# A change to a kernel

A Trainium2 kernel in Tile. Each change is traced through the code before it is run; then its result is given, and at the end why.

## The inputs

From the reference program:

~~~python
kernel_name = 'mk_adj_preln_d2_adj_512_aa432c'
def setup_inputs(seed: int = 0):
    np.random.seed(seed)
    _w = jnp.asarray
    def _rec_inputs():
        import jax
        import jax.numpy as jnp
        _gk = jax.random.key(seed)
        x = -0.0003929 + 0.9999 * jax.random.normal(jax.random.fold_in(_gk, 1), (32, 512, 512), jnp.float32)
        _w = (1.0 + jnp.arange(512, dtype=jnp.float32)) ** -0.5
        _w = _w / _w.mean()
        _pij = jnp.clip(0.03125 * _w[:, None] * _w[None, :], 0.0, 1.0)
        _a = jax.random.uniform(jax.random.fold_in(_gk, 2), (32, 512, 512)) < _pij
        _a = jnp.logical_or(_a, jnp.eye(512, dtype=bool))
        _af = _a.astype(jnp.float32)
        _af = _af * jax.random.uniform(jax.random.fold_in(_gk, 3), (32, 512, 512), jnp.float32, 0.05, 1)
        adj = _af
        _nm = jnp.ones((32, 512), dtype=bool)
        nodemask = jnp.where(_nm, 1.0, 0.0).astype(jnp.float32)
        return x, adj, nodemask
    x, adj, nodemask = _rec_inputs()
    def _L0_gnn_setup():
        import jax, jax.numpy as jnp
        import numpy as np
        EPS = 1e-06
        key = jax.random.key(seed)
        k1, k2, k3 = jax.random.split(key, 3)
        B, N, F, O = (8, 4096, 512, 512)
        x = jax.random.normal(k1, (B, N, F), dtype=jnp.float32)
        adj = jax.random.uniform(k2, (B, N, N), dtype=jnp.float32)
        W = jax.random.normal(k3, (O, 2 * F), dtype=jnp.float32) * (1.0 / np.sqrt(2 * F))
        return {'x': x, 'adj': adj, 'W': W}
    _L0_gnn_all = _L0_gnn_setup()
    _L0_gnn_in = {k: v for k, v in _L0_gnn_all.items() if k in ('W', )}
    del _L0_gnn_all
    def _L1_gnn_setup():
        import jax, jax.numpy as jnp
        import numpy as np
        B, N, IN_DIM, ATT_DIM = (2, 8192, 512, 512)
        key = jax.random.key(seed)
        k1, k2, k3, k4 = jax.random.split(key, 4)
        X = jax.random.normal(k1, (B, N, IN_DIM), dtype=jnp.float32)
        adj = jax.random.uniform(k2, (B, N, N), dtype=jnp.float32)
        mask = jnp.ones((B, N), dtype=jnp.float32)
        Wqk = jax.random.normal(k3, (IN_DIM, 2 * ATT_DIM), dtype=jnp.float32) / np.sqrt(IN_DIM)
        Wv = jax.random.normal(k4, (IN_DIM, IN_DIM), dtype=jnp.float32) / np.sqrt(IN_DIM)
        return {'X': X, 'adj': adj, 'mask': mask, 'Wqk': Wqk, 'Wv': Wv}
    _L1_gnn_all = _L1_gnn_setup()
    _L1_gnn_in = {k: v for k, v in _L1_gnn_all.items() if k in ('Wqk', 'Wv', )}
    del _L1_gnn_all
    return {
        "x": x,
        "adj": adj,
        "nodemask": nodemask,
        "L0_gnn_W": _L0_gnn_in["W"],
        "L1_gnn_Wqk": _L1_gnn_in["Wqk"],
        "L1_gnn_Wv": _L1_gnn_in["Wv"],
    }
~~~

## The kernel

This version passes the check below.

~~~python
import math
from contextlib import ExitStack
import concourse.bass as bass
import concourse.tile as tile
from concourse import mybir
from concourse.bass import ts
from concourse.masks import make_identity
from concourse._compat import with_exitstack
from concourse.bass_isa import ReduceOp
F32 = mybir.dt.float32
AF = mybir.ActivationFunctionType
ALU = mybir.AluOpType
AX = mybir.AxisListType
P = 128
DEG_EPS = 1e-6
LN_EPS = 1e-5
@with_exitstack
def kernel_body(
    ctx: ExitStack,
    tc: tile.TileContext,
    x: bass.AP,
    adj: bass.AP,
    nodemask: bass.AP,
    w0: bass.AP,
    wqk: bass.AP,
    wv: bass.AP,
    out: bass.AP,
):
    nc = tc.nc
    B, N, F = x.shape
    C = N // P
    H = F // 2
    Q = 4
    R = 32
    assert N == F == 512 and w0.shape[0] == F and wv.shape[1] == F
    scale = 1.0 / math.sqrt(wqk.shape[1] // 2)
    const = ctx.enter_context(tc.tile_pool(name="const", bufs=1))
    big = ctx.enter_context(tc.tile_pool(name="big", bufs=1))
    small = ctx.enter_context(tc.tile_pool(name="small", bufs=2))
    dram = ctx.enter_context(tc.tile_pool(name="dram", bufs=2, space=bass.MemoryType.DRAM))
    ps_m = ctx.enter_context(tc.tile_pool(name="ps_m", bufs=8, space=bass.MemoryType.PSUM))
    LEFT = {1: 0, 2: 1, 3: 2, 4: 3, 5: 4, 6: 5, 7: 6}
    RIGHT = {1: 0, 2: 2, 3: 3, 4: 1, 5: 4, 6: 5, 7: 6}
    def slots(tag, bufs, name, pool=None):
        return (pool or big).tile([P, 7, 2, H], F32, tag=tag, bufs=bufs, name=name)
    def block(name):
        return big.tile([P, 2, H], F32, tag="tmp", bufs=5, name=name)
    def mm_tile(name):
        return ps_m.tile([P, 2, H], F32, tag="m", name=name)
    def add(o, a, b):
        nc.vector.tensor_tensor(o, a, b, op=ALU.add)
    def sub(o, a, b):
        nc.vector.tensor_tensor(o, a, b, op=ALU.subtract)
    def copy(o, i):
        nc.scalar.activation(o, i, AF.Copy)
    def left_sums(t):
        def s(i):
            return t[:, i, :, :]
        return [
            lambda: add(s(4), s(2), s(3)), lambda: sub(s(6), s(0), s(2)),
            lambda: sub(s(5), s(4), s(0)), lambda: sub(s(2), s(1), s(5)),
        ]
    def right_sums(t):
        def s(i):
            return t[:, i, :, :]
        return [
            lambda: sub(s(4), s(1), s(0)), lambda: sub(s(6), s(3), s(1)),
            lambda: sub(s(5), s(3), s(4)), lambda: sub(s(1), s(2), s(5)),
        ]
    def both(f, g):
        return lambda: (f(), g())
    def product(name, terms, place, finish):
        def m(k, p, first):
            n = 0
            for lt, rt in terms:
                for rc in range(2):
                    for dk in range(2):
                        nc.tensor.matmul(
                            p[:, rc, :],
                            lt[:, LEFT[k], dk, ts(rc, P)],
                            rt[:, RIGHT[k], dk, :],
                            start=first and n == 0,
                            stop=True,
                            skip_group_check=True,
                        )
                        n += 1
                yield
        pp = mm_tile(f"pp_{name}")
        yield from m(1, pp, True)
        c11 = place(0, 0)
        copy(c11, pp)
        pr = mm_tile(f"pr_{name}")
        yield from m(2, pr, True)
        finish(0, 0, c11, pr, c11)
        yield from m(6, pp, False)
        c12 = place(0, 1)
        copy(c12, pp)
        pq = mm_tile(f"pq_{name}")
        yield from m(5, pq, True)
        m5 = block(f"m5_{name}")
        copy(m5, pq)
        yield from m(7, pp, False)
        c22 = place(1, 1)
        copy(c22, pp)
        finish(1, 1, c22, m5, c22)
        yield from m(3, pq, False)
        finish(0, 1, c12, pq, c12)
        yield from m(4, pp, False)
        finish(1, 0, None, pp, None)
    def run(order, products, plan):
        for n, k in enumerate(order):
            p = products[k]
            if p is not None:
                next(p)
            for f in plan.get(n, []):
                f()
            if p is not None and k not in order[n + 1:]:
                assert next(p, "end") == "end"
    PAIR = [0, 0, 1, 0, 1, 0, 1, 0, 1, 0, 1, 0, 1, 1]
    SINGLE = [0] * 14
    def by_rows(src):
        t = src.rearrange("(q c r) f -> q r c f", q=Q, c=C)
        return [t[q] for q in range(Q)]
    def load_rows(t, src):
        for q, rows in enumerate(by_rows(src)):
            nc.sync.dma_start(out=t[q * R:(q + 1) * R, :, :], in_=rows)
    def half_rows(src, h, name):
        t = big.tile([P, 2, 512], F32, tag="n", bufs=3, name=name)
        for q, rows in enumerate(by_rows(src)):
            nc.sync.dma_start(out=t[q * R:(q + 1) * R, :, :], in_=rows[:, 2 * h:2 * h + 2, :])
        return t
    def exchange(src, name, t=None, queue=None):
        if t is None:
            t = big.tile([P, 8, P], F32, tag="s", bufs=2, name=name)
        for q in range(Q):
            (queue or nc.sync).dma_start(out=t[q * R:(q + 1) * R, :, :], in_=src[:, :, ts(q, P)].rearrange("k r j -> r k j"))
        return t
    def turn(t, h, dst):
        o = dst[:, 2 * h:2 * h + 2, :, :].rearrange("p a b (k r) -> p k (a b) r", r=R)
        nc.vector.transpose(o, t.rearrange("p k (c r) -> p k c r", r=R))
    mhalf = const.tile([P, C], F32, name="mhalf")
    nc.vector.memset(mhalf, -0.5)
    identity = const.tile([P, P], F32, name="identity")
    make_identity(nc, identity)
    X, HT, AT, DEG, Y, H1M, H1T, U, V, W = ({} for _ in range(10))
    def load_x(b):
        X[b] = big.tile([P, C, 512], F32, tag="x", bufs=2, name=f"x_{b}")
        load_rows(X[b], x[b])
    def norm_tiles(name):
        mv = small.tile([P, C, 2], F32, tag=f"mv{name[0]}", name=f"mv{name}")
        rstd = small.tile([P, C], F32, tag=f"rstd{name[0]}", name=f"rstd{name}")
        nmr = small.tile([P, C], F32, tag=f"nmr{name[0]}", name=f"nmr{name}")
        return mv, rstd, nmr
    def statistics(src, t, c, name):
        st = small.tile([P, 6], F32, tag="st", bufs=4, name=f"st{name}_{c}")
        nc.vector.bn_stats(st, src)
        nc.vector.bn_aggr(t[0][:, c, :], st)
    def variance(t):
        mv, rstd, nmr = t
        nc.vector.tensor_scalar(rstd, mv[:, :, 1], LN_EPS, None, op0=ALU.add)
        nc.gpsimd.tensor_tensor(rstd, rstd, mhalf, op=ALU.pow)
    def shift(t):
        mv, rstd, nmr = t
        nc.vector.scalar_tensor_tensor(nmr, mv[:, :, 0], -1.0, rstd, op0=ALU.mult, op1=ALU.mult)
    def normalize(o, i, t, c):
        nc.scalar.activation(o, i, AF.Relu, scale=t[1][:, c:c + 1], bias=t[2][:, c:c + 1])
    def scratch(tag, name):
        return dram.tile([C, P, 512], F32, tag=tag, name=name)
    def halves(d):
        return d.rearrange("(h c) (q r) j -> h (c q) r j", h=2, q=Q)
    class Turned:
        def __init__(self, tag, b, bufs, held):
            self.d = scratch(f"d{tag}", f"d{tag}_{b}")
            self.tag, self.b, self.bufs, self.held = tag, b, bufs, held
            self.s = {}
        def read(self, h):
            self.s[h] = exchange(halves(self.d)[h], f"s{self.tag}_{self.b}_{h}")
        def turn(self, h):
            if h == 0:
                self.held[self.b] = slots(self.tag, self.bufs, f"{self.tag}_{self.b}")
            turn(self.s.pop(h), h, self.held[self.b])
        def sums(self, i):
            left_sums(self.held[self.b])[i]()
    class FrontH:
        def __init__(self, b):
            self.b = b
            self.to = Turned("hT", b, 1, HT)
            self.t = norm_tiles(f"0_{b}")
            self.n = {}
        def load(self, h):
            self.n[h] = half_rows(x[self.b], h, f"n_{self.b}_{h}")
        def stats(self, c):
            statistics(self.n[c // 2][:, c % 2, :], self.t, c, f"0_{self.b}")
        def write(self, c):
            v = self.n[c // 2][:, c % 2, :]
            normalize(v, v, self.t, c)
            nc.sync.dma_start(out=self.to.d[c], in_=v)
    class FrontA:
        def __init__(self, b):
            self.b = b
            self.to = Turned("aT", b, 2, AT)
            DEG[b] = small.tile([P, C], F32, tag="deg", bufs=4, name=f"deg_{b}")
            self.rdeg = small.tile([P, C], F32, tag="rdeg", name=f"rdeg_{b}")
            self.n = {}
        def load(self, h):
            self.n[h] = half_rows(adj[self.b], h, f"a_{self.b}_{h}")
        def sum(self, c):
            v = self.n[c // 2][:, c % 2, :]
            nc.scalar.activation(v, v, AF.Copy, accum_out=DEG[self.b][:, c:c + 1])
        def degrees(self, h):
            v = DEG[self.b][:, 2 * h:2 * h + 2]
            nc.vector.tensor_scalar(v, v, DEG_EPS, None, op0=ALU.max)
            nc.vector.reciprocal(self.rdeg[:, 2 * h:2 * h + 2], v)
        def write(self, c):
            v = self.n[c // 2][:, c % 2, :]
            nc.scalar.activation(v, v, AF.Copy, scale=self.rdeg[:, c:c + 1])
            nc.sync.dma_start(out=self.to.d[c], in_=v)
    class FrontH1:
        def __init__(self, b):
            self.b = b
            self.to = Turned("h1T", b, 1, H1T)
            self.t = norm_tiles(f"1_{b}")
        def stats(self, c):
            statistics(X[self.b][:, c, :], self.t, c, f"1_{self.b}")
        def rows(self, c):
            return H1M[self.b][:, 2 * (c // 2):2 * (c // 2) + 2, c % 2, :]
        def write(self, c):
            if c == 0:
                H1M[self.b] = slots("h1m", 1, f"h1m_{self.b}")
            normalize(self.rows(c), X[self.b][:, c, :].rearrange("p (a f) -> p a f", a=2), self.t, c)
            nc.sync.dma_start(out=self.to.d[c].rearrange("p (a f) -> p a f", a=2), in_=self.rows(c))
        def mask(self, c):
            nc.scalar.activation(self.rows(c), self.rows(c), AF.Copy, scale=mraw[:, c, self.b:self.b + 1])
        def sums(self, i):
            right_sums(H1M[self.b])[i]()
    def into(t):
        def finish(r, c, o, p, s):
            if s is None:
                copy(t[:, 2 * r + c, :, :], p)
            else:
                add(o, p, s)
        return (lambda r, c: t[:, 2 * r + c, :, :]), finish
    def layer0_y(b):
        y = Y[b] = slots("y", 1, f"y_{b}")
        place, finish = into(y)
        def end(r, c, o, p, s):
            finish(r, c, o, p, s)
            t = right_sums(y)
            if (r, c) == (0, 1):
                for f in t[:3]:
                    f()
            elif (r, c) == (1, 0):
                t[3]()
        return product(f"y_{b}", [(HT[b], w2R)], place, end)
    def layer0_out(b):
        def place(r, c):
            return block(f"o_{b}_{r}{c}")
        def finish(r, c, o, p, s):
            dst = X[b][:, 2 * r:2 * r + 2, ts(c, H)]
            if s is not None:
                add(o, p, s)
                p = o
            nc.vector.scalar_tensor_tensor(dst, p, 0.0, dst, op0=ALU.max, op1=ALU.add)
        return product(f"o_{b}", [(HT[b], w1R), (AT[b], Y[b])], place, finish)
    def layer1_u(b):
        u = U[b] = big.tile([P, 4, 2, H], F32, tag="u", bufs=1, name=f"u_{b}")
        return product(f"u_{b}", [(AT[b], H1M[b])], *into(u))
    def layer1_t(b):
        acc = W[b] = small.tile([P, 2, C], F32, tag="acc", name=f"acc_{b}")
        def place(r, c):
            return block(f"t_{b}_{r}{c}")
        def finish(r, c, o, p, s):
            if s is None:
                o = place(r, c)
            else:
                add(o, p, s)
                p = o
            for rc in range(2):
                nc.vector.scalar_tensor_tensor(
                    o[:, rc, :], p[:, rc, :], 1.0, U[b][:, 2 * r + c, rc, :],
                    op0=ALU.mult, op1=ALU.mult,
                    accum_out=acc[:, c, 2 * r + rc:2 * r + rc + 1],
                )
        return product(f"t_{b}", [(H1T[b], mR)], place, finish)
    def layer1_v(b):
        v = V[b] = big.tile([P, 4, 2, H], F32, tag="v", bufs=1, name=f"v_{b}")
        return product(f"v_{b}", [(H1T[b], vR)], *into(v))
    class Softmax:
        def __init__(self, b):
            self.b = b
            self.w = small.tile([P, C], F32, tag="w", name=f"w_{b}")
            self.e = small.tile([P, C], F32, tag="e", name=f"e_{b}")
            self.sm = small.tile([P, C], F32, tag="sm", name=f"sm_{b}")
            for n in ("top", "gtop", "ntop", "es", "gs", "rs"):
                setattr(self, n, small.tile([P, 1], F32, tag=n, name=f"{n}_{b}"))
        def scores(self):
            acc, w = W.pop(self.b), self.w
            add(w, acc[:, 0, :], acc[:, 1, :])
            nc.vector.tensor_tensor(w, w, DEG[self.b], op=ALU.mult)
            nc.vector.tensor_tensor(w, w, mcol[:, :, self.b], op=ALU.mult)
            nc.vector.tensor_reduce(self.top, w, AX.X, ALU.max)
        def maximum(self):
            nc.gpsimd.partition_all_reduce(self.gtop, self.top, channels=P, reduce_op=ReduceOp.max)
        def exponents(self):
            nc.vector.tensor_scalar(self.ntop, self.gtop, -1.0, None, op0=ALU.mult)
            nc.scalar.activation(self.e, self.w, AF.Exp, bias=self.ntop)
        def row_sum(self):
            nc.vector.tensor_reduce(self.es, self.e, AX.X, ALU.add)
            nc.gpsimd.partition_all_reduce(self.gs, self.es, channels=P, reduce_op=ReduceOp.add)
        def weights(self):
            nc.vector.reciprocal(self.rs, self.gs)
            nc.vector.tensor_scalar(self.sm, self.e, self.rs, None, op0=ALU.mult)
        def apply(self, c):
            o = X[self.b][:, c, :].rearrange("p (a f) -> p a f", a=2)
            nc.vector.scalar_tensor_tensor(
                o, V[self.b][:, 2 * (c // 2):2 * (c // 2) + 2, c % 2, :], self.sm[:, c:c + 1], o,
                op0=ALU.mult, op1=ALU.add,
            )
        def store(self, h):
            for q, dst in enumerate(by_rows(out[self.b])):
                nc.sync.dma_start(
                    out=dst[:, 2 * h:2 * h + 2, :], in_=X[self.b][q * R:(q + 1) * R, 2 * h:2 * h + 2, :]
                )
    w1R, w2R, mR, vR = (slots(n, 1, n, const) for n in ("w1R", "w2R", "mR", "vR"))
    def weight_source(src):
        return src.rearrange("(k r) j -> k r j", r=R)
    def turn_right(t, h, k, dst):
        nc.vector.transpose(
            dst[:, 2 * k + h, :, :].rearrange("p b (k r) -> p k b r", r=R),
            t[:, :, ts(k, 2 * R)].rearrange("p k (c r) -> p k c r", r=R),
        )
    def turn_rows(t, h, dst, ordered):
        t = t.rearrange("p k (a r) -> p k a r", r=R)
        if ordered:
            for q in range(2):
                o = dst.rearrange("p a (c q r) -> p q c a r", c=C, q=Q)[:, 2 * h + q]
                nc.vector.transpose(o, t[:, q * 4:(q + 1) * 4, :, :])
        else:
            nc.vector.transpose(dst[:, :, ts(h, H)].rearrange("p a (k r) -> p k a r", r=R), t)
    mcol = const.tile([P, C, B], F32, name="mcol")
    mraw = const.tile([P, C, B], F32, name="mraw")
    def whole(tag, name):
        return big.tile([P, C, 512], F32, tag=tag, bufs=1, name=name)
    def slot_rows(tag, name):
        t = slots(tag, 1, name)[:, 0:4, :, :].rearrange("p s b f -> p (s b f)")
        return t.rearrange("p (c f) -> p c f", c=C)
    def in_order(t):
        return t.rearrange("p (c q r) -> p q c r", c=C, q=Q)
    def natural(t):
        return t.rearrange("p (q c r) -> p q c r", c=C, q=Q)
    held = {}
    def turn_chunk(src, c, name):
        p = held[name, c] = mm_tile(f"{name}_{c}").rearrange("p a f -> p (a f)")
        for k in range(C):
            nc.tensor.transpose(p[:, ts(k, P)], src[:, ts(k, P)], identity)
    def keep_chunk(dst, c, name):
        copy(
            dst[:, 2 * (c // 2):2 * (c // 2) + 2, :, ts(c % 2, P)],
            held.pop((name, c)).rearrange("p (a b i) -> p a b i", a=2, b=2),
        )
    FH, FA, F1 = {}, {}, {}
    engines = {mybir.EngineType.PE, mybir.EngineType.Activation, mybir.EngineType.DVE, mybir.EngineType.SP}
    def start():
        load_x(0)
        s2 = [exchange(weight_source(w0[:, F:2 * F])[8 * h:8 * h + 8], f"sw2_{h}", queue=nc.scalar) for h in range(2)]
        fa = FA[0] = FrontA(0)
        fa.load(0)
        fa.load(1)
        s1 = exchange(weight_source(w0[:, 0:F]), "sw1", whole("v", "sw1").rearrange("p c (k f) -> p (c k) f", f=P))
        fh = FH[1] = FrontH(1)
        fh.load(0)
        sq = exchange(weight_source(wqk[:, 0:F]), "swq", whole("u", "swq").rearrange("p c (k f) -> p (c k) f", f=P))
        sk = exchange(
            weight_source(wqk[:, F:2 * F]), "swk", slot_rows("h1m", "swk").rearrange("p c (k f) -> p (c k) f", f=P)
        )
        t = norm_tiles("0_0")
        for c in range(C):
            statistics(X[0][:, c, :], t, c, "0_0")
        variance(t)
        shift(t)
        h0 = HT[0] = slots("hT", 1, "hT_0")
        for h in range(2):
            for k in range(2):
                turn_right(s2[h], h, k, w2R)
        for c in range(C):
            v = block(f"h_{c}").rearrange("p a f -> p (a f)")
            nc.scalar.activation(
                in_order(v), natural(X[0][:, c, :]), AF.Relu, scale=t[1][:, c:c + 1], bias=t[2][:, c:c + 1]
            )
            turn_chunk(v, c, "h")
            if c > 0:
                keep_chunk(h0, c - 1, "h")
        keep_chunk(h0, 3, "h")
        for f in right_sums(w2R)[:3] + left_sums(h0)[:3] + right_sums(w2R)[3:] + left_sums(h0)[3:]:
            f()
        a0 = AT[0] = slots("aT", 2, "aT_0")
        rows = {}
        def scale_a(c):
            rows[c] = block(f"a_{c}").rearrange("p a f -> p (a f)")
            nc.scalar.activation(
                in_order(rows[c]), natural(fa.n[c // 2][:, c % 2, :]), AF.Copy, scale=fa.rdeg[:, c:c + 1]
            )
        fa.sum(0)
        fa.sum(1)
        plan = {
            0: [lambda: fa.sum(2), lambda: fa.degrees(0)],
            1: [lambda: turn_right(s1[:, 0:8], 0, 0, w1R), lambda: turn_right(s1[:, 0:8], 0, 1, w1R), lambda: fa.sum(3)],
            2: [lambda: turn_right(s1[:, 8:16], 1, 0, w1R), lambda: turn_right(s1[:, 8:16], 1, 1, w1R),
                lambda: fa.degrees(1), lambda: scale_a(0)],
            3: [right_sums(w1R)[0], right_sums(w1R)[1], lambda: scale_a(1)],
            4: [right_sums(w1R)[2], right_sums(w1R)[3], lambda: scale_a(2), lambda: turn_chunk(rows[0], 0, "a")],
            5: [lambda: keep_chunk(a0, 0, "a"), lambda: turn_chunk(rows[1], 1, "a"), lambda: scale_a(3)],
            6: [lambda: keep_chunk(a0, 1, "a"), lambda: turn_chunk(rows[2], 2, "a")],
        }
        run(SINGLE[:7], [layer0_y(0)], plan)
        fh.load(1)
        fb = FA[1] = FrontA(1)
        fb.load(0)
        mt = block("mask")
        mask_sb = mt[:B, :, :].rearrange("b a f -> b (a f)")
        nc.sync.dma_start(out=mask_sb, in_=nodemask)
        wqT = slot_rows("h1T", "wqT")
        later = {}
        def at(n, f, *args):
            later.setdefault(n, []).append(lambda: f(*args))
        at(0, keep_chunk, a0, 2, "a")
        at(0, turn_chunk, rows[3], 3, "a")
        at(1, keep_chunk, a0, 3, "a")
        for k in range(4):
            at(2 + k // 2, left_sums(a0)[k])
        for c in range(C):
            at(4 + c, fh.stats, c)
            at(9 + c, fh.write, c)
        at(7, variance, fh.t)
        later.setdefault(8, []).append(lambda: shift(fh.t))
        at(5, fb.sum, 0)
        at(6, fb.sum, 1)
        at(6, fb.degrees, 0)
        at(7, fb.write, 0)
        at(8, fb.write, 1)
        def late_weights():
            held["wkT"] = whole("v", "wkT")
        def wv_rows():
            held["wv"] = whole("u", "wv")
            load_rows(held["wv"], wv)
        def wv_right(c):
            copy(
                vR[:, 2 * (c // 2):2 * (c // 2) + 2, c % 2, :], held["wv"][:, c, :].rearrange("p (a f) -> p a f", a=2)
            )
        at(8, turn_rows, sq[:, 0:8], 0, wqT, True)
        at(9, turn_rows, sq[:, 8:16], 1, wqT, True)
        at(9, wv_rows)
        at(10, late_weights)
        at(10, lambda: turn_rows(sk[:, 0:8], 0, held["wkT"], False))
        at(11, lambda: turn_rows(sk[:, 8:16], 1, held["wkT"], False))
        def mask_order():
            held["mk"] = block("mask_by")[:B, :, :].rearrange("b a f -> b (a f)")
            nc.vector.tensor_copy(
                in_order(held["mk"]), natural(mask_sb)
            )
        def mask_turn():
            p = held["pmk"] = mm_tile("pmk").rearrange("p a f -> p (a f)")[:, 0:C * B].rearrange("p (c b) -> p c b", c=C)
            for c in range(C):
                nc.tensor.transpose(p[:, c, :], held["mk"][:, ts(c, P)], identity[:B, :B])
        def mask_keep():
            nc.scalar.activation(mcol, held["pmk"], AF.Copy, scale=scale)
            nc.scalar.activation(mraw, held["pmk"], AF.Copy)
        at(2, mask_order)
        at(3, mask_turn)
        at(4, mask_keep)
        at(13, fh.to.read, 0)
        for c in range(2):
            at(12 + c, wv_right, c)
        run(SINGLE, [layer0_out(0)], later)
        plan = {}
        def at2(n, f, *args):
            plan.setdefault(n, []).append(lambda: f(*args))
        def multiply(d):
            p = held["m", d] = mm_tile(f"pm_{d}")
            for a in range(C):
                nc.tensor.matmul(
                    p.rearrange("p a f -> p (a f)"), wqT[:, a, ts(d, P)], held["wkT"][:, a, :],
                    start=(a == 0), stop=(a == C - 1),
                )
        def keep(d):
            copy(mR[:, 2 * (d // 2):2 * (d // 2) + 2, d % 2, :], held["m", d])
        for d in range(C):
            at2(3 * d, multiply, d)
        at2(0, fh.to.read, 1)
        f = F1[0] = FrontH1(0)
        for c in range(C):
            at2(c // 2, f.stats, c)
        at2(2, variance, f.t)
        at2(3, shift, f.t)
        for c in range(C):
            at2(3 + c, f.write, c)
            at2(7 + c, f.mask, c)
        for d in range(C):
            at2(3 * d + 3, keep, d)
        at2(4, fh.to.turn, 0)
        at2(5, fh.to.turn, 1)
        for k in range(4):
            at2(6 + k, fh.to.sums, k)
            at2(10 + k, f.sums, k)
        at2(4, fb.load, 1)
        f2 = FH[2] = FrontH(2)
        at2(8, f2.load, 0)
        at2(9, f2.load, 1)
        at2(11, f.to.read, 0)
        at2(12, f.to.read, 1)
        at2(13, wv_right, 2)
        at2(13, wv_right, 3)
        run(SINGLE, [None], plan)
        plan.clear()
        t1 = f.to
        at2(0, fb.sum, 2)
        at2(1, fb.sum, 3)
        at2(2, fb.degrees, 1)
        at2(3, fb.write, 2)
        at2(4, fb.write, 3)
        at2(3, t1.turn, 0)
        at2(4, t1.turn, 1)
        at2(4, fb.to.read, 0)
        at2(6, fb.to.read, 1)
        for c in range(C):
            at2(c, f2.stats, c)
            at2(5 + c, f2.write, c)
        at2(4, variance, f2.t)
        plan[5].insert(0, lambda: shift(f2.t))
        at2(7, fb.to.turn, 0)
        at2(9, fb.to.turn, 1)
        for k in range(4):
            at2(10 + k, fb.to.sums, k)
        fc = FA[2] = FrontA(2)
        at2(5, fc.load, 0)
        at2(8, fc.load, 1)
        at2(9, load_x, 1)
        at2(9, fc.sum, 0)
        at2(10, fc.sum, 1)
        at2(10, fc.degrees, 0)
        at2(11, fc.write, 0)
        at2(12, fc.write, 1)
        f3 = FH[3] = FrontH(3)
        at2(12, f3.load, 0)
        at2(12, fc.to.read, 0)
        at2(13, f3.load, 1)
        run(PAIR, [layer0_y(1), layer1_u(0)], plan)
    with tc.manual_schedule(engines=engines):
        start()
        for i in range(1, B + 1):
            plan = {}
            def at(n, f, *args):
                plan.setdefault(n, []).append(lambda: f(*args))
            if i + 1 < B:
                ta, th = FA[i + 1].to, FH[i + 1].to
                n = 1 if i > 1 else 5
                at(1, ta.turn, 0)
                at(n + 2, ta.turn, 1)
                at(3, th.read, 0)
                at(n + 4, th.read, 1)
                for k in range(4):
                    at(n + 3 + k, ta.sums, k)
            if i == 1:
                for c in (2, 3):
                    at(c - 2, FA[2].sum, c)
                    at(c, FA[2].write, c)
                plan[2].insert(0, lambda: FA[2].degrees(1))
                at(3, ta.read, 1)
                for k in range(4):
                    at(k, right_sums(mR)[k])
                    at(4 + k, right_sums(vR)[k])
                    at(10 + k, F1[0].to.sums, k)
            if i + 2 < B:
                f = FH[i + 2]
                for c in range(C):
                    at(6 + c, f.stats, c)
                at(9, variance, f.t)
                at(10, shift, f.t)
                for c in range(C):
                    at(10 + c, f.write, c)
            if i < B:
                run(SINGLE, [layer0_out(i)], plan)
            plan = {}
            if i < B:
                f = F1[i] = FrontH1(i)
                for c in range(C):
                    at(c // 2, f.stats, c)
                at(2, variance, f.t)
                at(3, shift, f.t)
                for c in range(C):
                    at(3 + c, f.write, c)
                    at(7 + c, f.mask, c)
                at(10, f.sums, 0)
                for k in range(1, 4):
                    at(10 + k, f.sums, k)
            if i + 1 < B:
                at(1, th.turn, 0)
                at(2, th.turn, 1)
                for k in range(4):
                    at(5 + k, th.sums, k)
            if i + 2 < B:
                f = FA[i + 2] = FrontA(i + 2)
                at(0, f.load, 0)
                at(1, f.load, 1)
            if i < B:
                at(10, F1[i].to.read, 0)
                at(12, F1[i].to.read, 1)
            if i == B:
                s = Softmax(B - 1)
                for n, f in ((8, s.scores), (9, s.maximum), (10, s.exponents), (11, s.row_sum), (12, s.weights)):
                    at(n, f)
            run(
                PAIR if i < B else sorted(PAIR), [layer1_t(i - 1), layer1_v(i - 1)], plan,
            )
            if i == B:
                for c in range(C):
                    s.apply(c)
                    if c % 2:
                        s.store(c // 2)
                break
            plan = {}
            s = Softmax(i - 1)
            for n, f in ((0, s.scores), (1, s.maximum), (2, s.exponents), (3, s.row_sum), (4, s.weights)):
                at(n, f)
            for c in range(C):
                at(5 + c, s.apply, c)
            at(6, s.store, 0)
            at(8, s.store, 1)
            t1 = F1[i].to
            at(3, t1.turn, 0)
            at(4, t1.turn, 1)
            for k in range(4):
                at(9 + k, t1.sums, k)
            if i + 2 < B:
                f = FA[i + 2]
                for h in range(2):
                    for c in range(2):
                        at(1 + 5 * h + c, f.sum, 2 * h + c)
                        at(4 + 5 * h + c, f.write, 2 * h + c)
                    at(3 + 5 * h, f.degrees, h)
                at(9, f.to.read, 0)
                at(12, f.to.read, 1)
            if i + 1 < B:
                at(11, load_x, i + 1)
            if i + 3 < B:
                f = FH[i + 3] = FrontH(i + 3)
                at(12, f.load, 0)
                at(13, f.load, 1)
            run(PAIR, [layer0_y(i + 1) if i + 1 < B else None, layer1_u(i)], plan)
_INS = ['x', 'adj', 'nodemask', 'L0_gnn_W', 'L1_gnn_Wqk', 'L1_gnn_Wv']
_OUTS = [((32, 512, 512), 'float32')]
def kernel(**inputs):
    import numpy as _np
    import concourse.bacc as _bacc
    import concourse.tile as _tile
    from concourse import mybir as _mybir
    from concourse.bass_utils import run_bass_kernel_spmd as _run
    nc = _bacc.Bacc("TRN2", target_bir_lowering=False, num_devices=1)
    arrays, args = {}, []
    for name in _INS:
        a = _np.ascontiguousarray(inputs[name])
        arrays[f"in_{name}_dram"] = a
        args.append(nc.dram_tensor(f"in_{name}_dram", a.shape, _mybir.dt.from_np(a.dtype), kind="ExternalInput").ap())
    for i, (shape, dtype) in enumerate(_OUTS):
        dt = _mybir.dt.from_np(_np.dtype(dtype))
        args.append(nc.dram_tensor(f"out_{i}_dram", shape, dt, kind="ExternalOutput").ap())
    with _tile.TileContext(nc) as tc:
        kernel_body(tc, *args)
    r = _run(nc, [arrays], core_ids=[0])
    got = tuple(r.results[0][f"out_{i}_dram"] for i in range(len(_OUTS)))
    return got[0]
~~~

## The check

Each version is built for the chip and then run in the instruction-level simulator with its race detector on. The run must end, and the outputs must be finite and agree with the reference within bounds. A version can fail by a data race, a semaphore race, a deadlock, NaN or inf, wrong values, a read of memory that it has not written, or a refusal by the build. The simulator fills memory that was never written with NaN and refuses most reads of bytes that still belong to an earlier tile. Tile gives a tile its slot at its first write; tiles of one tag take their slots in the order in which the code first writes them, while other ready work may be reordered; a deadlock over slots is found when the kernel is built.

## Change 1, to the kernel above

~~~diff
--- before.py
+++ after.py
@@ -129,11 +129,11 @@
         for q, rows in enumerate(by_rows(src)):
             nc.sync.dma_start(out=t[q * R:(q + 1) * R, :, :], in_=rows[:, 2 * h:2 * h + 2, :])
         return t
-    def exchange(src, name, t=None, queue=None):
+    def exchange(src, name, t=None):
         if t is None:
             t = big.tile([P, 8, P], F32, tag="s", bufs=2, name=name)
         for q in range(Q):
-            (queue or nc.sync).dma_start(out=t[q * R:(q + 1) * R, :, :], in_=src[:, :, ts(q, P)].rearrange("k r j -> r k j"))
+            nc.sync.dma_start(out=t[q * R:(q + 1) * R, :, :], in_=src[:, :, ts(q, P)].rearrange("k r j -> r k j"))
         return t
     def turn(t, h, dst):
         o = dst[:, 2 * h:2 * h + 2, :, :].rearrange("p a b (k r) -> p k (a b) r", r=R)
@@ -362,7 +362,7 @@
     engines = {mybir.EngineType.PE, mybir.EngineType.Activation, mybir.EngineType.DVE, mybir.EngineType.SP}
     def start():
         load_x(0)
-        s2 = [exchange(weight_source(w0[:, F:2 * F])[8 * h:8 * h + 8], f"sw2_{h}", queue=nc.scalar) for h in range(2)]
+        s2 = [exchange(weight_source(w0[:, F:2 * F])[8 * h:8 * h + 8], f"sw2_{h}") for h in range(2)]
         fa = FA[0] = FrontA(0)
         fa.load(0)
         fa.load(1)
@@ -478,10 +478,12 @@
         def multiply(d):
             p = held["m", d] = mm_tile(f"pm_{d}")
             for a in range(C):
-                nc.tensor.matmul(
-                    p.rearrange("p a f -> p (a f)"), wqT[:, a, ts(d, P)], held["wkT"][:, a, :],
-                    start=(a == 0), stop=(a == C - 1),
-                )
+                for e in range(C):
+                    nc.tensor.matmul(
+                        p.rearrange("p a f -> p (a f)")[:, ts(e, P)], wqT[:, a, ts(d, P)],
+                        held["wkT"][:, a, ts(e, P)],
+                        start=(a == 0 and e == 0), stop=True, skip_group_check=True,
+                    )
         def keep(d):
             copy(mR[:, 2 * (d // 2):2 * (d // 2) + 2, d % 2, :], held["m", d])
         for d in range(C):
@@ -535,14 +537,8 @@
         at2(5, fc.load, 0)
         at2(8, fc.load, 1)
         at2(9, load_x, 1)
-        at2(9, fc.sum, 0)
-        at2(10, fc.sum, 1)
-        at2(10, fc.degrees, 0)
-        at2(11, fc.write, 0)
-        at2(12, fc.write, 1)
         f3 = FH[3] = FrontH(3)
         at2(12, f3.load, 0)
-        at2(12, fc.to.read, 0)
         at2(13, f3.load, 1)
         run(PAIR, [layer0_y(1), layer1_u(0)], plan)
     with tc.manual_schedule(engines=engines):
@@ -551,25 +547,28 @@
             plan = {}
             def at(n, f, *args):
                 plan.setdefault(n, []).append(lambda: f(*args))
-            if i + 1 < B:
-                ta, th = FA[i + 1].to, FH[i + 1].to
-                n = 1 if i > 1 else 5
-                at(1, ta.turn, 0)
-                at(n + 2, ta.turn, 1)
-                at(3, th.read, 0)
-                at(n + 4, th.read, 1)
-                for k in range(4):
-                    at(n + 3 + k, ta.sums, k)
             if i == 1:
-                for c in (2, 3):
-                    at(c - 2, FA[2].sum, c)
-                    at(c, FA[2].write, c)
-                plan[2].insert(0, lambda: FA[2].degrees(1))
-                at(3, ta.read, 1)
+                f, ta, th = FA[2], FA[2].to, FH[2].to
+                for h in range(2):
+                    for c in range(2):
+                        at(3 * h + c, f.sum, 2 * h + c)
+                        at(3 * h + c + 2, f.write, 2 * h + c)
+                    plan[3 * h + 2].insert(0, lambda h=h: FA[2].degrees(h))
+                    at(5 + 3 * h, ta.read, h)
+                    at(9 + 3 * h, ta.turn, h)
+                    at(10 + 3 * h, th.read, h)
                 for k in range(4):
                     at(k, right_sums(mR)[k])
                     at(4 + k, right_sums(vR)[k])
                     at(10 + k, F1[0].to.sums, k)
+            elif i + 1 < B:
+                ta, th = FA[i + 1].to, FH[i + 1].to
+                at(1, ta.turn, 0)
+                at(3, ta.turn, 1)
+                at(3, th.read, 0)
+                at(5, th.read, 1)
+                for k in range(4):
+                    at(4 + k, ta.sums, k)
             if i + 2 < B:
                 f = FH[i + 2]
                 for c in range(C):
@@ -594,8 +593,9 @@
                 for k in range(1, 4):
                     at(10 + k, f.sums, k)
             if i + 1 < B:
-                at(1, th.turn, 0)
-                at(2, th.turn, 1)
+                n = 1 if i > 1 else 3
+                at(n, th.turn, 0)
+                at(n + 1, th.turn, 1)
                 for k in range(4):
                     at(5 + k, th.sums, k)
             if i + 2 < B:
@@ -626,6 +626,9 @@
                 at(5 + c, s.apply, c)
             at(6, s.store, 0)
             at(8, s.store, 1)
+            if i == 1:
+                for k in range(4):
+                    at(5 + k, FA[2].to.sums, k)
             t1 = F1[i].to
             at(3, t1.turn, 0)
             at(4, t1.turn, 1)
~~~

### Trace

1. The diff, hunk by hunk.
 - `exchange`: loses `queue`; all four DMAs go on `nc.sync`. Touches tag "s" tiles.
 - `start()`: `sw2_0` and `sw2_1` move from the ACT queue to the SP queue.
 - `multiply`: each 512-column matmul becomes four of 128 columns, in one bank of tag "m".
 - The last `run` of `start()`: loses `fc.sum` 0 and 1, `fc.degrees(0)`, `fc.write` 0 and 1, and `fc.to.read(0)`. Touches `a_2_0` (tag "n"), `DEG[2]`, scratch `daT_2`, tag "s".
 - i = 1, `layer0_out(1)`: now holds all four sums and writes, both degrees, reads and turns of `FA[2]`, and later `th.read`s. For i > 1 the positions are spelled out.
 - `th.turn`: at 3 and 4 for i = 1.
 - i = 1, last run: gains `FA[2].to.sums` at 5 to 8.

2. The `exchange` hunk. The other callers never gave `queue`, so no caller passes a missing argument. `sw2_0` and `sw2_1` take the two "s" slots. Each DMA writes 32 partitions from an external input, and `turn_right(s2[h], h, k, w2R)` reads afterwards. The next "s" tile is `s_hT_1_0`, at position 13 of `layer0_out(0)`, long after those reads. Plain copies are legal on SP, so this hunk closes.

3. `multiply`. Does the second column group accumulate onto stale data? The tile is [128, 2, 256] fp32, 2048 bytes, one bank. At a=0, e=0 `start` is true; the Trainium skill's PSUM page says this clears the bits of the whole bank over the quadrants written, here all four. At a=0, e=1 the bits of columns 128 to 255 are clear, so that write overwrites and sets them. At a=1, e=0 the bits are set and it adds. At a=3, e=3 the last quarter has its four terms. No second start falls in the bank. `wqT[:, a, ts(d, P)]` is [128,128] and the moving operand is [128,128]; the result is [128,128]. The sums are those of the old form.

4. i = 1, the data order for `FA[2]`. With h=0: sum 0 at 0, sum 1 at 1, write 0 at 2, write 1 at 3; with h=1: sum 2 at 3, sum 3 at 4, write 2 at 5, write 3 at 6. `plan[2].insert(0, ...)` puts `degrees(0)` ahead of write 0, and `plan[5].insert(0, ...)` puts `degrees(1)` ahead of write 2. Both lists exist by then, since the inner loop has filled them. `h=h` binds the value. Reads come at 5 (rows 0 and 1 written at 2 and 3) and at 8 (rows 2 and 3 written at 5 and 6). Turns come at 9 and 12. Every producer precedes its reader.

5. Tag "s", two slots, in that run: `s_aT_2_0` at 5, `s_aT_2_1` at 8, turn 0 at 9, `s_hT_2_0` at 10, turn 1 at 12, `s_hT_2_1` at 13. At most two live at once. The next run turns them at 3 and 4, before `F1[1].to.read` at 10 and 12. This tag closes.

6. `AT[2]` sums at 5 to 8 of the Y/U run of i = 1 come after both turns, and `layer0_out(2)` reads `AT[2]` in i = 2. Tag "aT" has two slots: `AT[0]` was last read by `layer1_u(0)` in `start()`, and `AT[1]` is live. `th.sums` at 5 to 8 follow `th.turn` at 3 and 4. `HT[2]` is first written there, after `layer0_out(1)` has ended its reads of `HT[1]`. All in place.

7. The removed block: who depended on it? `a_2_0` is loaded by `at2(5, fc.load, 0)` and `a_2_1` by `at2(8, fc.load, 1)`. Their tile is `big.tile([P, 2, 512], F32, tag="n", bufs=3, name=name)`. The lines kept after the block are `at2(12, f3.load, 0)` and `at2(13, f3.load, 1)`, which take two more "n" tiles. Does a slot exist for each?

8. Before the change, in the last run of `start()`: `n_2_0` is done after `f2.write(1)` at 6 and `n_2_1` after `f2.write(3)` at 8. `a_1_1` is done after `fb.write(3)` at 4. So `a_2_0` at 5 has a slot (`n_2_0`, `n_2_1` and `a_2_0` make three). `a_2_1` at 8 takes that of `n_2_0`. `n_3_0` at 12 takes that of `n_2_1`. `fc.write(1)` at 12 is the last use of `a_2_0`, so `n_3_1` at 13 takes its slot: a live set of `a_2_1`, `n_3_0`, `n_3_1`.

9. After the change: at position 13 the tiles `a_2_0` and `a_2_1` are both loaded and neither is consumed, since `f.sum` and `f.write` for rows 0 and 1 now stand in the run of i = 1. `n_3_0` holds the third slot, and its first reader is `f.stats` at 6 of i = 1. `n_3_1` is a fourth live tile over three slots.

10. Can the fourth load merely wait? Its first write is `nc.sync.dma_start(...)` in `half_rows`, on SP. It waits for the release of one of the three. The earliest is `a_2_0`, whose last accessor is `nc.sync.dma_start(out=self.to.d[c], in_=v)` of `write(1)`, also on SP and written later, at position 3 of the i = 1 run. `a_2_1` and `n_3_0` are likewise released only by later SP stores.

11. Could the later store be issued first? The whole body stands under `tc.manual_schedule(engines=engines)`, and `engines` contains `mybir.EngineType.SP`; the name and the hand-placed positions say that SP keeps the written order. The load is then ahead of the store it needs: load of `n_3_1` needs the slot of `a_2_0`, which needs the store of row 1, which stands behind that load. ACT's work does not break the circle, since the release needs the SP store itself. This does not depend on timing.

12. Do later iterations show the same? For i = 1, third run, `FA[3]` writes are at 4, 5, 9 and 10 and `FH[4]` loads at 12 and 13, so the "n" tiles are free by then. The excess is at one place, the end of `start()`.

13. Weighing. The split matmuls, the queue move and the new positions of reads, turns and sums all hold. The fault is the removed consumption of `a_2_0` ahead of the kept `f3.load(1)`: four live tiles in three slots, with the releasing store behind the waiting load on SP. The forecast is a deadlock over slots, found at the build; the residual doubt is only whether SP's order is truly fixed by `manual_schedule`.

Verdict before the run: it deadlocks (chance of passing: 4 in 100).

### Result

The version deadlocked.

~~~text
DeadlockException: Deadlock detected!
Tile n_3_1_760 (needed by I-761, InstDMACopy from kernel.py::130) is waiting for a slot of tag 'n' of pool 'big' (bufs=3); all of that tag's slots are held by a_2_0_672, a_2_1_707, n_3_0_749.
If the tiles on a line above must be live at the same time, raise bufs= for their tag or give some of them another tag.
  line 670, in kernel: with _tile.TileContext(nc) as tc:
~~~

## Trying a fix

Steps 9 and 10 found this fault: n_3_1_760 is the fourth tile, I-761 is its waiting load, and a_2_0_672, a_2_1_707 and n_3_0_749 hold bufs=3. The load must follow the store of row 1, at position 3 of i = 1.

~~~diff
--- before.py
+++ after.py
@@ -540,5 +540,4 @@
         f3 = FH[3] = FrontH(3)
         at2(12, f3.load, 0)
-        at2(13, f3.load, 1)
         run(PAIR, [layer0_y(1), layer1_u(0)], plan)
     with tc.manual_schedule(engines=engines):
@@ -550,4 +549,5 @@
             if i == 1:
                 f, ta, th = FA[2], FA[2].to, FH[2].to
+                at(4, FH[3].load, 1)
                 for h in range(2):
                     for c in range(2):
~~~

At position 4 the SP store that frees a_2_0 is already ahead of the load, so three slots suffice. The first reader of n_3_1 is f.stats for row 2 at 8, and a_3_0 is loaded only in the next run, after all four older tiles are consumed. No tile or byte is added. The remaining risk is a second fault that the build stop hid among the moved reads and turns; the counts for tags s, aT and hT hold. Chance of passing: 92 in 100.

The patched version passed the check.

The patched version passed the check, so the build found no slot cycle and the simulated outputs agreed; it was not run on a chip. The patch cures the fault and keeps every hunk of the change, though no run tested a hunk alone. It gives up the early place of the load of `n_3_1`, which is now written in the first run of i = 1 and no longer at the end of `start()`. "The load must follow the store of row 1" holds for three slots with the other three loads left in place; more `bufs` was not tried.

## Why change 1 failed

The rule that decides the case comes from the stated check and the message: a tile takes its slot at its first write, and that write waits while all `bufs` slots of its tag are held. A wait is fatal when the release stands behind it in the same kept order. Before the change, `at2(12, fc.write, 1)` stood ahead of `at2(13, f3.load, 1)` and protected that load. That SP keeps the written order is likely, from `tc.manual_schedule(engines=engines)`.

On a chip. The build stops while the instructions are being ordered, so no program exists and nothing reaches a chip.

The trace in hindsight. Steps 8 to 10 decided it, and they hold. Step 11 inferred from the name `manual_schedule` that SP keeps the written order. The deadlock and the pass after one load was moved agree with that, but neither message states it. The patched version keeps the split matmuls, the queue move and the shifted reads, turns and sums, so the conclusions of steps 2 to 6 stand for this check. The trace named no second fault, and none showed.

To carry over. When the consumers of a rotating tile are moved later, list the loads of the same tag that stay in place. Count the live tiles against `bufs` at each one, and see whether the last use that would free a slot stands behind the waiting load in an order that is kept.
